# A change to a kernel

A Trainium2 kernel in raw Bass. Each change is traced through the code before it is run; then its result is given, and at the end why.

## The kernel

This version passes the check below. Parts that the changes do not touch are left out, as marked.

~~~python
import itertools
from contextlib import ExitStack
import concourse.bass as bass
from concourse import mybir
ALU = mybir.AluOpType
ACT = mybir.ActivationFunctionType
F32 = mybir.dt.float32
F32R = mybir.dt.float32r
BF16 = mybir.dt.bfloat16
U32 = mybir.dt.uint32
P = 128
# ... lines 12 to 17 stand in the diff
EXPONENT = 0x7F800000
# ... lines 19 to 36 stand in the diff
def number_jobs():
    found = {}
    for k, users in enumerate(BANKS):
        before, fills = None, 0
        for job in users:
            fills += job[0] not in ("inter", "down")
# ... lines 43 to 49 stand in the diff
    CONV = HID + 2 * NS
    I = gate_w.shape[1]
    TAPS = 4
    NT = S // P
    NN = NB * NT
    NC = S // LC
    KT = DIM // P
    NM = HID // P
    NV = CONV // P
    NI = I // P
    NG = H // 2
    GM = NG // NM
    SH = S // 2
    NP = NI * 2 * NB
# ... lines 64 to 66 left out
    with ExitStack() as ctx:
        def sb(name, shape, dt=F32):
            return ctx.enter_context(nc.sbuf_tensor(name, shape, dt))
# ... lines 70 to 81 stand in the diff
        heads = sb("heads", [P, 2])
        dscale = sb("dscale", [P, DIM])
        half_gscale = sb("half_gscale", [P, NI])
        guscale = sb("guscale", [P, NI])
# ... lines 86 to 98 left out
        xn = sb("xn", [P, NT, DIM])
        xn_hi = sb("xn_hi", [P, NB, KT, S], F32R)
        xn_lo = sb("xn_lo", [P, NB, KT, S], F32R)
# ... lines 102 to 123 stand in the diff
        sq2 = sb("sq2", [P, 2, P])
# ... lines 125 to 131 left out
        at = list(itertools.accumulate((0, NV * TAPS, NV, NM, NM, NI, NI, 1, 1)))
        convw = par[:, at[0]:at[1]].rearrange("p (v k) -> p v k", k=TAPS)
        convb, normw, dcol, gscale, uscale, dt_bias, a_log = (par[:, at[i]:at[i + 1]] for i in range(1, 8))
        mix_flat = mix[:, :, :, :].rearrange("p n g t -> p (n g t)")
        wide = 2 * NS + H
        w_nat = {"bcdt": mix_flat[:, 0:KT * wide].rearrange("p (k c) -> p k c", k=KT),
                 "x": mix_flat[:, KT * wide:KT * (wide + HID)].rearrange("p (k c) -> p k c", k=KT),
# ... lines 139 to 146 stand in the diff
        up_nat = xbc_flat[:, KT * I:2 * KT * I]
        down_nat = sz[:, 1, :, :].rearrange("p m t -> p (m t)")[:, 0:KT * I]
        full = [sem(f"bank{i}_full") for i in range(8)]
        x_in = [sem(f"x_in{h}") for h in range(NN // 2)]
        w_in = {part: sem(f"w_{part}_in") for part in w_order}
# ... lines 152 to 155 left out
        masks_step, masks_ready = sem("masks_step"), sem("masks_ready")
        zeros_ready, half_ready = sem("zeros_ready"), sem("half_ready")
# ... lines 158 to 160 left out
        w_hi_ready, w_lo_ready, wo_ready = sem("w_hi_ready"), sem("w_lo_ready"), sem("wo_ready")
        expo_step, magic_ready, added, ffn_q_ready = (
            sem("expo_step"), sem("magic_ready"), sem("added"), sem("ffn_q_ready"))
        xn_hi_ready, xn_lo_ready = sem("xn_hi_ready"), sem("xn_lo_ready")
# ... lines 165 to 181 stand in the diff
            sem(n) for n in ("gate_ready", "fuse_ready", "hi_ready", "lo_ready", "down_done"))
        y_ready, square_ready, sq2_ready, sqsum_ready = (
            sem(n) for n in ("y_ready", "square_ready", "sq2_ready", "sqsum_ready"))
        ms_ready, rrms_ready, ffn_out, ffn_added, res_ready, stored = (
            sem(n) for n in ("ms_ready", "rrms_ready", "ffn_out", "ffn_added", "res_ready", "stored"))
        def wait_filled(eng, name, n=0):
            k, _, fills = JOB[name, n]
            eng.wait_ge(full[k], fills)
            return bank[k]
        def bank_of(name, n=0):
            return bank[JOB[name, n][0]]
# ... lines 193 to 199 left out
        def read_out(name, n):
            kind, _, i = name.rpartition("_")
            i = int(i) if i.isdigit() else 0
            return {
                "xn": lambda: (xn_lo_ready, n * KT + i + 1),
# ... lines 205 to 217 stand in the diff
                "out": lambda: (res_ready, n + 1),
# ... lines 219 to 221 left out
        def _(sp):
# ... lines 223 to 232 left out
            sp.dma_start(up_nat.rearrange("p (k i) -> p k i", i=I),
                         up_w.rearrange("(k p) i -> p k i", p=P)).then_inc(up_in, 16)
            sp.dma_start(w_nat["z"], w_z).then_inc(w_in["z"], 16)
            load_x(2)
            load_x(3)
# ... lines 238 to 273 stand in the diff
        def _(pool):
            pool.memset(ident[:, :], 0.0).then_inc(ident_zero, 1)
            pool.memset(minus_half[:, :], -0.5).then_inc(half_ready, 1)
            pool.memset(tri[:, :], 1.0).then_inc(masks_step, 1)
# ... lines 278 to 291 left out
            def round_weights(i, nat, q, arrived):
                pool.wait_ge(magic_ready, i + 1)
                pool.wait_ge(arrived, 16)
                pool.tensor_tensor(nat, nat, magic[i % 2], ALU.add).then_inc(added, 1)
# ... lines 296 to 311 stand in the diff
                pool.wait_ge(xdt_ready, n + 1)
                if n >= 2:
                    wait_states_made(pool, n - 2)
                pool.tensor_tensor(xw[:, n % 2, :].rearrange("p (h q) -> p h q", q=HP),
# ... lines 316 to 337 left out
            def zero_inter(b):
                if b:
                    wait_filled(pool, "y", b * NT - 2)
                pool.memset(inter[0:LC, b * NT % 2, :], 0.0).then_inc(inter_zero, 1)
            reciprocal_std(0)
# ... lines 343 to 363 stand in the diff
                k = NP // 2 + 2 * n
                if 0 < n < NN:
# ... lines 366 to 370 left out
                if 0 < n < NN - 1:
                    decayed_x(n + 1)
                if n:
# ... lines 374 to 381 stand in the diff
                    add_ffn(2)
# ... lines 383 to 390 left out
        def _(pe):
            def claim(name, n=0):
                k, before, _ = JOB[name, n]
                if before:
                    pe.wait_ge(*read_out(*before))
                return bank[k]
            def fill(name, n=0):
                return full[JOB[name, n][0]]
# ... lines 399 to 407 left out
            def in_projection(name, b, col):
                to = claim(name, b)
                ops = [(w, a, k) for w, a in ((w_hi, xn_hi), (w_lo, xn_hi), (w_hi, xn_lo)) for k in range(KT)]
                for n, (w, a, k) in enumerate(ops):
                    last = pe.matmul(to[:, :], w[:, k, col:col + P], a[:, b, k, :],
                                     start=(n == 0), stop=(n == len(ops) - 1))
                last.then_inc(fill(name, b), 1)
# ... lines 415 to 421 stand in the diff
                        last = pe.matmul(to[0:H, t * P:(t + 1) * P], part[:, t, :], tri[:, :],
                                         start=(n == 0), stop=(n == 2))
                last.then_inc(fill("csT", b), 1)
                to = claim("cs", b)
                for t in range(NT):
                    for n, part in enumerate(parts):
                        pe.matmul(to[:, t * H:(t + 1) * H], tri[:, :], part[:, t, :], start=(n == 0), stop=(n == 2))
                for t in range(NT):
                    for n, part in enumerate(parts):
                        pe.matmul(to[:, P + t * H:P + (t + 1) * H], suffix[:, :], part[:, t, :],
                                  start=(n == 0), stop=(n == 2))
                for c in range(NC):
                    for n, part in enumerate(parts):
                        last = pe.matmul(to[:, 2 * P + c * H:2 * P + (c + 1) * H], whole[:, c % 2, :],
                                         part[:, c // 2, :], start=(n == 0), stop=(n == 2))
                last.then_inc(fill("cs", b), 1)
# ... lines 438 to 444 left out
            def gate_up(k):
                h, i = divmod(k, NI)
                b, half = divmod(h, 2)
                if k == 0:
                    pe.wait_ge(ffn_q_ready, 2)
                to = claim("gu", k)
                for at, q in ((0, gate_q), (SH, up_q)):
                    for n, (part, kt) in enumerate([(part, kt) for kt in range(KT) for part in (xn_hi, xn_lo)]):
                        last = pe.matmul(to[:, at:at + SH], q[:, kt, i * P:(i + 1) * P],
                                         part[:, b, kt, half * SH:(half + 1) * SH],
                                         start=(n == 0), stop=(n == 2 * KT - 1))
                last.then_inc(fill("gu", k), 1)
# ... lines 457 to 468 left out
            def turn_tokens(n):
                b, t = divmod(n, NT)
                cols = slice(t * P, (t + 1) * P)
                to = claim("xtok", n)
# ... lines 473 to 490 stand in the diff
                for e in range(2):
                    if t or e:
                        c = 2 * n + e
                        pe.wait_ge(state_ready, states_before(c))
                        at = t * P + e * LC
                        pe.matmul(to[e * LC:(e + 1) * LC, :], xbc[:, b, 5, at:at + LC], state[:, c % 3, :],
                                  start=True, stop=True).then_inc(inter_done, 1)
            def within_chunks(n):
                b, t = divmod(n, NT)
                to = claim("y", n)
                if n == 0:
                    pe.wait_ge(diag_ready, NM)
                for m in range(NM):
                    pe.matmul(to[:, m * P:(m + 1) * P], diag_d[:, m, :], xbc[:, b, m, t * P:(t + 1) * P],
# ... lines 505 to 524 stand in the diff
                to = claim("out", n)
                if n == 0:
                    pe.wait_ge(wo_ready, NM)
# ... lines 528 to 576 left out
            for j in range(NP // 2):
# ... lines 578 to 586 left out
                    turn_dt(1)
# ... lines 588 to 615 stand in the diff
                    down(k + 1)
# ... lines 617 to 620 left out
        def _(act):
# ... lines 622 to 653 left out
            def w_out_normed():
                act.wait_ge(w_out_in, 16)
                for m in range(NM):
                    act.activation(woT[:, m, :], wo_nat[:, m, :], ACT.Copy,
                                   scale=normw[:, m:m + 1]).then_inc(wo_ready, 1)
            def diagonals():
                for m in range(NM):
                    act.activation(diag_d[:, m, :], ident[:, :], ACT.Copy, scale=dcol[:, m:m + 1]).then_inc(diag_ready, 1)
            def cs_by_head(b):
# ... lines 663 to 669 stand in the diff
                               ACT.Exp).then_inc(decays_ready, 1)
                act.activation(decay_out[:, b, :, :], src[:, P:2 * P].rearrange("p (t h) -> p t h", h=H),
                               ACT.Exp).then_inc(decays_ready, 1)
# ... lines 673 to 683 left out
            def gate(k):
                i = k % NI
                src = wait_filled(act, "gu", k)
                if k >= 3:
                    act.wait_ge(lo_ready, k - 2)
                if k < BY_TANH:
                    act.activation(fuse[:, k % 3, :], src[:, 0:SH], ACT.Silu,
                                   scale=gscale[:, i:i + 1]).then_inc(gate_ready, 1)
                else:
                    if k == BY_TANH:
                        act.wait_ge(half_scales_ready, 1)
                    act.activation(fuse[:, k % 3, :], src[:, 0:SH], ACT.Tanh,
                                   scale=half_gscale[:, i:i + 1]).then_inc(gate_ready, 1)
            def fuse_high(k):
                act.wait_ge(fuse_ready, k + 1)
                if k >= 3:
                    act.wait_ge(down_done, k - 2)
# ... lines 701 to 715 stand in the diff
                for e in range(2):
                    for j in range(2):
# ... lines 718 to 731 stand in the diff
                if n:
# ... lines 733 to 767 left out
            for j in range(NP // 2):
                if j:
                    gate(j + 2)
                if j + 2 < NV:
# ... lines 772 to 779 stand in the diff
                    fuse_high(j + 2)
                if 0 < j <= NV - NM:
                    silu_conv(NM + j - 1, 0)
                if NM <= j < NM + NV:
                    silu_conv(j - NM, 1)
                if j == NM:
# ... lines 786 to 791 stand in the diff
                    squares(n - 1)
# ... lines 793 to 820 stand in the diff
            def masks():
                dve.wait_ge(masks_step, 5)
                dve.memset(whole[0:LC, 0, :], 1.0).then_inc(masks_ready, 1)
# ... lines 824 to 832 stand in the diff
                    if t % 2 == 0:
# ... lines 834 to 893 left out
            def split_da(b):
# ... lines 895 to 901 left out
                dve.tensor_tensor(rest1[:, :, :], da, da_hi[:, :, :], ALU.subtract).then_inc(dtok_step, 1)
                dve.wait_ge(dtok_step, 3 * b + 2)
# ... lines 904 to 919 stand in the diff
                dve.wait_ge(dtok_ready, b + 1)
                if n >= 2:
                    dve.wait_ge(xdiag_ready, 4 * n - 4)
                    dve.wait_ge(xw_ready, n - 1)
# ... lines 924 to 939 stand in the diff
                src = wait_filled(dve, "s", c)
                new = state[:, (c + 1) % 3, :]
# ... lines 942 to 947 stand in the diff
                    dve.wait_ge(state_ready, n)
                    dve.tensor_tensor(new.rearrange("p (h q) -> p h q", q=HP),
                                      state[:, c % 3, :].rearrange("p (h q) -> p h q", q=HP),
                                      by_head(decay_all[:, b, c % NC, :], [P, H, HP]), ALU.mult).then_inc(state_scaled, 1)
                    dve.wait_ge(state_scaled, n - b)
                    dve.tensor_tensor(new, new, src[:, :], ALU.add).then_inc(state_ready, 1)
            def scale_inter(n):
                b, t = divmod(n, NT)
                if n >= 2:
                    wait_filled(dve, "y", n - 2)
                if t == 0:
                    dve.wait_ge(inter_zero, b + 1)
                dve.wait_ge(inter_done, states_before(2 * n + 1))
                rows = slice(LC if t == 0 else 0, P)
                count = P - rows.start
                src = bank_of("inter", n)
                dve.tensor_tensor(inter[rows, n % 2, :].rearrange("p (h q) -> p h q", q=HP),
                                  src[rows, :].rearrange("p (h q) -> p h q", q=HP),
                                  by_head(decay_in[rows, b, t, :], [count, H, HP]), ALU.mult).then_inc(inter_ready, 1)
# ... lines 967 to 971 left out
            def fuse_up(k):
# ... lines 973 to 975 left out
                if k >= BY_TANH:
                    scale = guscale
                    dve.scalar_tensor_tensor(out=fuse[:, k % 3, :], in0=fuse[:, k % 3, :], scalar=1.0,
                                             in1=src[:, 0:SH], op0=ALU.add, op1=ALU.mult).then_inc(tanh_applied, 1)
                    dve.wait_ge(tanh_applied, k - BY_TANH + 1)
                    dve.wait_ge(scales_ready, 1)
                dve.scalar_tensor_tensor(out=fuse[:, k % 3, :], in0=src[:, SH:2 * SH], scalar=scale[:, k % NI:k % NI + 1],
# ... lines 983 to 1002 stand in the diff
                src = wait_filled(dve, "y", n)
                dve.wait_ge(sz_ready, NM * (b + 1))
                dve.tensor_tensor(sz[:, b, :, cols], src[:, :].rearrange("p (m l) -> p m l", m=NM), sz[:, b, :, cols],
                                  ALU.mult).then_inc(y_ready, 1)
# ... lines 1007 to 1047 left out
            other_taps(0, 1, b=0)
# ... lines 1049 to 1055 stand in the diff
            fuse_up(0)
# ... lines 1057 to 1062 left out
            for j in range(NP // 2):
# ... lines 1064 to 1067 left out
                if j + 2 < NV:
                    other_taps(j + 2, b=1)
                if j == NM:
# ... lines 1071 to 1115 stand in the diff
    from concourse import mybir as _mybir
    from concourse.bass_utils import run_bass_kernel_spmd as _run
    of = {n.split("_", 1)[1]: _np.asarray(a) for n, a in inputs.items()}
    hid = of["attn_norm_w"].shape[0]
    h = of["attn_A_log"].shape[0]
    dim = of["attn_x"].shape[2]
# ... lines 1122 to 1125 left out
    params = _np.concatenate(
        [of["attn_conv_w"].reshape(-1, P, 4).transpose(1, 0, 2).reshape(P, -1), _by_partition(of["attn_conv_b"]),
         _by_partition(of["attn_norm_w"]), _by_partition(_np.repeat(of["attn_D"], hid // h)),
         _by_partition(of["ffn_gate_scale"]), _by_partition(of["ffn_up_scale"]), heads], axis=1)
# ... lines 1130 to 1135 stand in the diff
    nc = _bacc.Bacc("TRN2", target_bir_lowering=False, num_devices=1)
# ... lines 1137 to 1146 left out
~~~

## The check

Each version is built for the chip and then run in the instruction-level simulator with its race detector on. The run must end, and the outputs must be finite and agree with the reference within bounds. A version can fail by a data race, a semaphore race, a deadlock, NaN or inf, wrong values, a read of memory that it has not written, or a refusal by the build. The simulator fills memory that was never written with NaN and refuses most reads of bytes that still belong to an earlier tile. The race detector takes semaphore waits and drains, with what follows from them, as order. Queue order serves between TensorE's matmuls and transposes, except in the row-tile case below; on another engine it does not order a compute instruction's write after an earlier compute instruction's read, whatever the distance. It also counts as data races, when nothing orders them, two engines on one PSUM bank and 32-partition quadrant, reads included; two matmuls from different row tiles of one tiling mode into one bank and quadrant; and two Pool instructions in which different Q7 cores both read or both write the same 16 partitions, the cores being counted from each operand's start partition. A wait on an engine's compute instruction covers its earlier compute instructions. Most reads of SBUF or PSUM bytes last written under another tensor's name are refused, padding included.

## Change 1, to the kernel above

~~~diff
--- before.py
+++ after.py
@@ -12,6 +12,7 @@
 LC = 64
 NS = 128
 HP = 16
+SEG_ROWS = LC + 12
 LN_EPS = 1e-5
 RMS_EPS = 1e-6
 DT_MIN, DT_MAX = 0.001, 0.1
@@ -19,18 +20,22 @@
 E4M3_MIN_NORMAL = 2.0 ** -6
 ROUND_TO_E4M3 = 1.5 * 2.0 ** 20
 CONV_ORDER = (4, 5, 0, 1, 2, 3)
+def in_turn(*jobs):
+    return [job for group in itertools.zip_longest(*jobs) for job in group if job]
 BANKS = [
-    [("xn_0", 0), ("conv_3", 0), ("dtok", 1)] + [("xtok", n) for n in range(8)]
-    + [("squares", 7)],
-    [("xn_1", 0), ("csT", 0), ("z_1", 0)] + [("btcb", n) for n in range(8)],
+    [("xn_0", 0), ("conv_3", 0), ("dtok", 1), ("xtok", 0)]
+    + in_turn([("xtok", n + 1) for n in range(7)], [("inter", n) for n in range(8)]) + [("squares", 7)],
+    [("xn_1", 0), ("csT", 0), ("z_1", 0), ("btcb", 0), ("btcb", 1)]
+    + in_turn([("s", 2 * n) for n in range(8)], [("btcb", n + 2) for n in range(6)]),
     [("dt", 0), ("dtok", 0), ("cs", 0), ("z_2", 0)] + [("gu", k) for k in range(3, 14, 2)]
-    + [("s", c) for c in range(1, 16) if c % 8 != 7],
-    [("conv_4", 0), ("xn_0", 1), ("z_0", 0), ("gu", 1), ("conv_5", 1), ("conv_2", 1), ("z_1", 1), ("s", 0)]
-    + [("inter", n) for n in range(8)],
+    + [("seg", 4 * n + q) for n in range(8) for q in (1, 3)],
+    [("conv_4", 0), ("xn_0", 1), ("z_0", 0), ("gu", 1), ("conv_5", 1), ("conv_2", 1), ("z_1", 1)]
+    + [("seg", 4 * n + q) for n in range(8) for q in (0, 2)],
     [("conv_5", 0), ("xn_1", 1), ("dt", 1), ("z_3", 0), ("conv_0", 1), ("conv_3", 1), ("z_2", 1), ("cs", 1)]
     + [("y", n) for n in range(8)],
-    [("conv_0", 0), ("conv_4", 1), ("conv_1", 1), ("z_0", 1), ("z_3", 1), ("csT", 1)]
-    + [("out", n) for n in range(8)],
+    [("conv_0", 0), ("conv_4", 1), ("conv_1", 1), ("z_0", 1), ("z_3", 1), ("csT", 1), ("s", 1)]
+    + [job for n in range(1, 8) for job in (("s", 2 * n + 1), ("out", n - 1)) if job != ("s", 7) and job != ("s", 15)]
+    + [("out", 7)],
     [("conv_1", 0)] + [("gu", k) for k in range(0, 14, 2)] + [("gu", k) for k in range(14, 24)],
     [("conv_2", 0)] + [("down", h) for h in range(4)],
 ]
@@ -43,7 +48,7 @@
             found[job] = k, before, fills
             before = job
     return found
-def mamba_and_ffn_block(nc, x, w_bcdt, w_x, w_z, params, w_out_t, gate_w, up_w, down_w, down_scale, out):
+def mamba_and_ffn_block(nc, x, w_bcdt, w_x, w_z, params, w_out_t, seg_s, seg_l, gate_w, up_w, down_w, down_scale, out):
     NB, S, DIM = x.shape
     HID = w_z.shape[2]
     H = w_bcdt.shape[2] - 2 * NS
@@ -70,12 +75,11 @@
         def sem(name):
             return ctx.enter_context(nc.semaphore(name))
         bank = [ctx.enter_context(nc.psum_tensor(f"bank{i}", [P, 512], F32)) for i in range(8)]
-        cs_dram = nc.dram_tensor("cs_scratch", [NB, H, S], F32).ap()
+        cs_dram = nc.dram_tensor("cs_scratch", [NB, 3, H, S], BF16).ap()
         ident = sb("ident", [P, P])
         tri = sb("tri", [P, P], BF16)
         suffix = sb("suffix", [P, P], BF16)
         whole = sb("whole", [P, 2, P], BF16)
-        causal = sb("causal", [P, LC])
         ones = sb("ones", [P, 1])
         minus_half = sb("minus_half", [P, NT])
         par = sb("par", [P, params.shape[1]])
@@ -102,22 +106,23 @@
         xbc = sb("xbc", [P, NB, NV, S])
         sz = sb("sz", [P, NB, NM, S])
         dtA = sb("dtA", [P, S])
-        csT = sb("csT", [H, S])
+        cs_parts = sb("cs_parts", [H, 3, S], BF16)
+        cs_rest = sb("cs_rest", [H, S])
+        at_s = [sb(f"at_s{i}", [SEG_ROWS, NG, P], BF16) for i in range(2)]
+        at_l = [sb(f"at_l{i}", [SEG_ROWS, NG, P], BF16) for i in range(2)]
         dtok = sb("dtok", [P, NB, NT, H])
         rest1 = sb("rest1", [P, NT, H])
         da_hi = sb("da_hi", [P, NT, H], BF16)
         da_mid = sb("da_mid", [P, NT, H], BF16)
         da_lo = sb("da_lo", [P, NT, H], BF16)
-        cs_s = sb("cs_s", [P, NB, NG, NC])
         decay_in = sb("decay_in", [P, NB, NT, H])
         decay_out = sb("decay_out", [P, NB, NT, H])
         decay_all = sb("decay_all", [P, NB, NC, H])
-        cbm = sb("cbm", [P, 2, 2, LC])
-        mix = sb("mix", [P, 3, NG, P])
+        mix = sb("mix", [P, 2, NG, P])
         xdiag = sb("xdiag", [P, 2, 2, HID])
         xdt = sb("xdt", [P, 2, HID])
         xw = sb("xw", [P, 2, HID])
-        btok = sb("btok", [P, 2, 2, NS])
+        btcb = sb("btcb", [P, 2, 2 * P])
         state = sb("state", [P, 3, HID])
         inter = sb("inter", [P, 2, HID])
         square = sb("square", [P, NM, P])
@@ -139,8 +144,8 @@
                  "z": mix_flat[:, KT * (wide + HID):KT * (wide + 2 * HID)].rearrange("p (k c) -> p k c", k=KT)}
         w_cols = {"bcdt": slice(2 * HID, 2 * HID + wide), "x": slice(HID, 2 * HID), "z": slice(0, HID)}
         w_order = ("bcdt", "x", "z")
-        wo_nat = mix_flat[:, 11 * DIM:11 * DIM + 2 * HID].rearrange("p (m o) -> p m o", o=DIM)
-        magic = [mix_flat[:, 11 * DIM + 2 * HID:11 * DIM + 2 * HID + KT * I],
+        wo_nat = mix_flat[:, KT * (wide + 2 * HID):KT * (wide + 2 * HID) + 2 * HID].rearrange("p (m o) -> p m o", o=DIM)
+        magic = [state[:, :, :].rearrange("p c q -> p (c q)")[:, 0:KT * I],
                  xdiag[:, :, :, :].rearrange("p n e q -> p (n e q)")[:, 0:KT * I]]
         xbc_flat = xbc[:, 1, :, :].rearrange("p v t -> p (v t)")
         gate_nat = xbc_flat[:, 0:KT * I]
@@ -165,17 +170,17 @@
         dt_exp, dt_ln, dt_clipped, da_ready = sem("dt_exp"), sem("dt_ln"), sem("dt_clipped"), sem("da_ready")
         a_exp, a_neg = sem("a_exp"), sem("a_neg")
         dtok_ready, dtok_step, da_split = sem("dtok_ready"), sem("dtok_step"), sem("da_split")
-        csT_ready, cs_stored, decays_ready, cs_s_ready = (
-            sem(n) for n in ("csT_ready", "cs_stored", "decays_ready", "cs_s_ready"))
-        cs_spread = [sem(f"cs_spread{i}") for i in range(3)]
+        cs_high, cs_rest_ready, cs_mid, cs_split, cs_stored, decays_ready = (
+            sem(n) for n in ("cs_high", "cs_rest_ready", "cs_mid", "cs_split", "cs_stored", "decays_ready"))
+        seg_static = [sem(f"seg_static{i}") for i in range(2)]
+        seg_rows = [sem(f"seg_rows{i}") for i in range(2)]
         tap_done, tap_step, conv_done, silu_done, sz_ready = (
             sem(n) for n in ("tap_done", "tap_step", "conv_done", "silu_done", "sz_ready"))
-        cbm_ready, xdt_ready, xdiag_ready, xw_ready, btok_ready, diag_ready = (
-            sem(n) for n in ("cbm_ready", "xdt_ready", "xdiag_ready", "xw_ready", "btok_ready", "diag_ready"))
+        xdt_ready, xdiag_ready, xw_ready, btcb_ready, diag_ready = (
+            sem(n) for n in ("xdt_ready", "xdiag_ready", "xw_ready", "btcb_ready", "diag_ready"))
         state_scaled, state_ready, inter_done, inter_zero, inter_ready = (
             sem(n) for n in ("state_scaled", "state_ready", "inter_done", "inter_zero", "inter_ready"))
-        seg_ready, seg_capped, seg_exp, mix_ready = (
-            sem("seg_ready"), sem("seg_capped"), sem("seg_exp"), sem("mix_ready"))
+        seg_exp, mix_ready = sem("seg_exp"), sem("mix_ready")
         half_scales_ready, scales_ready, tanh_applied = (
             sem(n) for n in ("half_scales_ready", "scales_ready", "tanh_applied"))
         gate_ready, fuse_ready, hi_ready, lo_ready, down_done = (
@@ -205,13 +210,14 @@
                 "dt": lambda: (dt_exp, n + 1),
                 "conv": lambda: (conv_done, n * NV + CONV_ORDER.index(i) + 1),
                 "dtok": lambda: (dtok_step, 3 * n + 2),
-                "cs": lambda: (cs_s_ready, 4 * n + 4),
-                "csT": lambda: (csT_ready, n + 1),
+                "cs": lambda: (decays_ready, 3 * n + 3),
+                "csT": lambda: (cs_rest_ready, n + 1),
                 "z": lambda: (sz_ready, n * NM + i + 1),
                 "gu": lambda: (fuse_ready, n + 1),
                 "down": lambda: (ffn_out, 2 * n + 2),
                 "xtok": lambda: (xdt_ready, n + 1),
-                "btcb": lambda: (cbm_ready, 4 * n + 4),
+                "btcb": lambda: (btcb_ready, n + 1),
+                "seg": lambda: (mix_ready, n + 1),
                 "s": lambda: (state_ready, states_before(n) + 1),
                 "inter": lambda: (inter_ready, n + 1),
                 "y": lambda: (y_ready, n + 1),
@@ -238,36 +244,42 @@
             sp.dma_start(down_nat.rearrange("p (k i) -> p k i", i=DIM),
                          down_w.rearrange("(k p) i -> p k i", p=P)).then_inc(down_in, 16)
             sp.dma_start(dscale[:, :], down_scale.partition_broadcast(P)).then_inc(down_scale_in, 16)
+            for i in range(2):
+                sp.dma_start(at_s[i][:, :, :].rearrange("p g t -> p (g t)").bitcast(U32), seg_s).then_inc(seg_static[i], 16)
+                sp.dma_start(at_l[i][:, :, :].rearrange("p g t -> p (g t)").bitcast(U32), seg_l).then_inc(seg_static[i], 16)
             def store_cs(b):
-                sp.wait_ge(csT_ready, b + 1)
-                sp.dma_start(cs_dram[b], csT[:, :]).then_inc(cs_stored, 16)
-            def spread_cs(n):
+                sp.wait_ge(cs_split, b + 1)
+                sp.dma_start(cs_dram[b].rearrange("k h t -> h k t"), cs_parts[:, :, :]).then_inc(cs_stored, 16)
+            def load_cs(n):
                 b, t = divmod(n, NT)
                 sp.wait_ge(cs_stored, 16 * (b + 1))
-                if n >= 3:
-                    wait_filled(sp, "y", n - 3)
-                elif n == 0:
-                    sp.wait_ge(w_lo_ready, 3 * KT)
-                elif n == 1:
-                    sp.wait_ge(wo_ready, NM)
-                    sp.wait_ge(ffn_q_ready, 3)
-                for j in range(2):
-                    src = bass.AP(tensor=cs_dram.tensor, offset=(b * H + j) * S + t * P,
-                                  ap=[[0, LC], [2 * S, NG], [1, P]])
-                    sp.dma_start(mix[j * LC:(j + 1) * LC, n % 3, :, :], src).then_inc(cs_spread[n % 3], 16)
+                if n < 2:
+                    sp.wait_ge(seg_static[n], 32)
+                else:
+                    wait_filled(sp, "seg", 4 * (n - 2) + 2)
+                    wait_filled(sp, "seg", 4 * (n - 2) + 3)
+                for i in range(2):
+                    rows = slice(LC + 3 * i, LC + 3 * (i + 1))
+                    sp.dma_start(at_l[n % 2][rows, :, :],
+                                 bass.AP(tensor=cs_dram.tensor, offset=(b * 3 * H + i) * S + t * P,
+                                         ap=[[H * S, 3], [2 * S, NG], [1, P]])).then_inc(seg_rows[n % 2], 16)
+                    rows = slice(LC + 6 + 3 * i, LC + 9 + 3 * i)
+                    sp.dma_start(at_s[n % 2][rows, :, :].rearrange("p g (j s) -> p (g j) s", j=2),
+                                 bass.AP(tensor=cs_dram.tensor, offset=b * 3 * H * S + t * P + i * LC,
+                                         ap=[[H * S, 3], [S, H], [1, LC]])).then_inc(seg_rows[n % 2], 16)
             def store(n):
                 b, t = divmod(n, NT)
                 sp.wait_ge(res_ready, n + 1)
                 sp.dma_start(out[b, t * P:(t + 1) * P, :], x_sb[:, n, :]).then_inc(stored, 16)
             store_cs(0)
-            for n in range(3):
-                spread_cs(n)
+            load_cs(0)
+            load_cs(1)
             store_cs(1)
-            for n in range(3, NN):
-                spread_cs(n)
-                if n >= 5:
-                    store(n - 5)
-            for n in range(NN - 5, NN):
+            for n in range(2, NN):
+                load_cs(n)
+                if n >= 3:
+                    store(n - 3)
+            for n in range(NN - 3, NN):
                 store(n)
             sp.wait_ge(stored, 16 * NN)
         @block.gpsimd
@@ -296,16 +308,10 @@
                 pool.wait_ge(added, i + 1)
                 pool.tensor_tensor(q[:, :, :].rearrange("p k i -> p (k i)"), nat, magic[i % 2],
                                    ALU.subtract).then_inc(ffn_q_ready, 1)
-            def segments(n, parts=(0, 1)):
-                b, t = divmod(n, NT)
-                pool.wait_ge(cs_spread[n % 3], 32 * (n // 3 + 1))
-                pool.wait_ge(cs_s_ready, 4 * (b + 1))
-                for part in parts:
-                    gs = slice(part * NG // 2, (part + 1) * NG // 2)
-                    seg = mix[:, n % 3, gs, :].rearrange("p g (e l) -> p g e l", l=LC)
-                    at_s = cs_s[:, b, gs, 2 * t:2 * t + 2]
-                    pool.tensor_tensor(seg, at_s.unsqueeze(3).broadcast_to([P, NG // 2, 2, LC]), seg,
-                                       ALU.subtract).then_inc(seg_ready, 1)
+            def cs_low(b):
+                pool.wait_ge(cs_mid, b + 1)
+                pool.tensor_tensor(cs_parts[:, 2, :], cs_rest[:, :], cs_parts[:, 1, :],
+                                   ALU.subtract).then_inc(cs_split, 1)
             def decayed_x(n):
                 b, t = divmod(n, NT)
                 pool.wait_ge(decays_ready, 3 * (b + 1))
@@ -343,21 +349,19 @@
             round_weights(0, gate_nat, gate_q, gate_in)
             reciprocal_std(1)
             round_weights(1, up_nat, up_q, up_in)
+            cs_low(0)
             round_weights(2, down_nat, down_q, down_in)
             pool.memset(xdiag[:, :, :, :], 0.0).then_inc(zeros_ready, 1)
-            pool.memset(btok[:, :, :, :], 0.0).then_inc(zeros_ready, 1)
             zero_inter(0)
             for j in range(NP // 2):
                 fuse_low(j)
                 if j == NI + 1:
                     add_ffn(0)
                     add_ffn(1)
-                if j in (NI - 1, NI):
-                    segments(0, (j - NI + 1,))
                 if j == NI + 2:
                     decayed_x(0)
-                if j in (NI + 3, NI + 4):
-                    segments(1, (j - NI - 3,))
+                if j == NI + 5:
+                    cs_low(1)
             fuse_low(NP // 2)
             fuse_low(NP // 2 + 1)
             for n in range(NN + 1):
@@ -374,8 +378,6 @@
                     reciprocal_rms(n - 1)
                 if k + 3 < NP:
                     fuse_low(k + 3)
-                if n + 2 < NN:
-                    segments(n + 2)
                 if n == NT - 1:
                     zero_inter(1)
                 if n == 1:
@@ -415,7 +417,7 @@
             parts = (da_hi, da_mid, da_lo)
             def sums_of_da(b):
                 to = claim("csT", b)
-                pe.wait_ge(masks_ready, 7)
+                pe.wait_ge(masks_ready, 5)
                 pe.wait_ge(da_split, b + 1)
                 for t in range(NT):
                     for n, part in enumerate(parts):
@@ -473,18 +475,33 @@
                 for m in range(NM):
                     last = turn(to[:, m * P:(m + 1) * P], xbc[:, b, m, cols], P)
                 last.then_inc(fill("xtok", n), 1)
+            def tokens_of_b(n):
+                b, t = divmod(n, NT)
+                cols = slice(t * P, (t + 1) * P)
                 to = claim("btcb", n)
                 turn(to[:, 0:P], xbc[:, b, 4, cols], P)
-                pe.matmul(to[:, P:2 * P], xbc[:, b, 4, cols], xbc[:, b, 5, cols],
-                          start=True, stop=True).then_inc(fill("btcb", n), 1)
-            def chunk_state(c):
-                n, e = divmod(c, 2)
-                to = claim("s", c)
-                if e == 0:
-                    pe.wait_ge(btok_ready, 2 * n + 2)
-                    pe.wait_ge(xw_ready, n + 1)
-                pe.matmul(to[:, :], btok[:, n % 2, e, :], xw[:, n % 2, :], start=True,
-                          stop=True).then_inc(fill("s", c), 1)
+                for e in range(2):
+                    at = t * P + e * LC
+                    last = pe.matmul(to[:, P + e * LC:P + (e + 1) * LC],
+                                     xbc[:, b, 4, at:at + LC].unsqueeze(1).broadcast_to([P, 2, LC]),
+                                     xbc[:, b, 5, at:at + LC], start=True, stop=True)
+                last.then_inc(fill("btcb", n), 1)
+            def segments(n, q):
+                to = claim("seg", 4 * n + q)
+                if q == 0:
+                    pe.wait_ge(seg_rows[n % 2], 64 * (n // 2 + 1))
+                for i in range(GM):
+                    last = pe.matmul(to[:, i * P:(i + 1) * P], at_s[n % 2][:, GM * q + i, :],
+                                     at_l[n % 2][:, GM * q + i, :], start=True, stop=True)
+                last.then_inc(fill("seg", 4 * n + q), 1)
+            def chunk_states(n):
+                pe.wait_ge(btcb_ready, n + 1)
+                pe.wait_ge(xw_ready, n + 1)
+                for e in range(1 + (n % NT < NT - 1)):
+                    rows = slice(e * LC, (e + 1) * LC)
+                    to = claim("s", 2 * n + e)
+                    pe.matmul(to[:, :], btcb[rows, n % 2, 0:P], xw[rows, n % 2, :], start=True,
+                              stop=True).then_inc(fill("s", 2 * n + e), 1)
             def from_states(n):
                 b, t = divmod(n, NT)
                 to = claim("inter", n)
@@ -505,20 +522,19 @@
                               start=(m == 0), stop=False, skip_group_check=True)
                 pe.wait_ge(xdiag_ready, 4 * n + 4)
                 for m in range(NM):
-                    if m % 2 == 0:
-                        pe.wait_ge(mix_ready, 2 * n + m // 2 + 1)
+                    pe.wait_ge(mix_ready, 4 * n + m + 1)
                     for e in range(2):
                         for i in range(GM):
                             g = m * GM + i
                             at = m * P + e * LC
                             pe.matmul(to[32 * i:32 * (i + 1), at:at + LC],
                                       xdiag[:, n % 2, e, 32 * g:32 * (g + 1)],
-                                      mix[:, n % 3, g, e * LC:(e + 1) * LC],
+                                      mix[:, n % 2, g, e * LC:(e + 1) * LC],
                                       start=False, stop=False, skip_group_check=True)
                 pe.wait_ge(inter_ready, n + 1)
                 for m in range(NM):
                     last = pe.matmul(to[:, m * P:(m + 1) * P], inter[:, n % 2, m * P:(m + 1) * P], ident[:, :],
-                                     start=False, stop=True, skip_group_check=True)
+                                     start=False, stop=True, is_transpose=True, skip_group_check=True)
                 last.then_inc(fill("y", n), 1)
             def out_projection(n):
                 b, t = divmod(n, NT)
@@ -588,28 +604,43 @@
                 if j == NV:
                     pe.wait_ge(silu_done, NV)
                     turn_tokens(0)
+                    tokens_of_b(0)
+                if j == NV + 1:
+                    tokens_of_b(1)
+                if j == NV + 2:
+                    sums_of_da(1)
                 if j == NV + 4:
-                    sums_of_da(1)
-                if j == NV + 5:
-                    turn_tokens(1)
+                    segments(0, 0)
+            segments(0, 1)
             down(NP // 2 - 1)
+            segments(0, 2)
+            segments(0, 3)
             for n in range(NN):
                 k = NP // 2 + 2 * n
-                chunk_state(2 * n)
-                if n and n + 1 < NN:
+                chunk_states(n)
+                if n + 1 < NN:
+                    segments(n + 1, 0)
+                if k + 2 < NP:
+                    gate_up(k + 2)
+                if n + 1 < NN:
+                    segments(n + 1, 1)
                     if n + 1 == NT:
                         pe.wait_ge(silu_done, 2 * NV)
                     turn_tokens(n + 1)
-                if k + 2 < NP:
-                    gate_up(k + 2)
                 if n:
                     out_projection(n - 1)
+                if n + 1 < NN:
+                    segments(n + 1, 2)
                 if k < NP:
                     down(k)
-                if n % NT < NT - 1:
-                    chunk_state(2 * n + 1)
+                if n + 2 < NN:
+                    if n + 2 == NT:
+                        pe.wait_ge(silu_done, 2 * NV)
+                    tokens_of_b(n + 2)
                 if k + 3 < NP:
                     gate_up(k + 3)
+                if n + 1 < NN:
+                    segments(n + 1, 3)
                 if n:
                     sum_of_squares(n - 1)
                 if k < NP:
@@ -663,7 +694,9 @@
                 src = wait_filled(act, "csT", b)
                 if b:
                     act.wait_ge(cs_stored, 16 * b)
-                act.activation(csT[:, :], src[0:H, :], ACT.Copy).then_inc(csT_ready, 1)
+                act.activation(cs_parts[:, 0, :], src[0:H, :], ACT.Copy).then_inc(cs_high, 1)
+                act.wait_ge(cs_rest_ready, b + 1)
+                act.activation(cs_parts[:, 1, :], cs_rest[:, :], ACT.Copy).then_inc(cs_mid, 1)
             def decays(b):
                 src = wait_filled(act, "cs", b)
                 act.activation(decay_in[:, b, :, :], src[:, 0:P].rearrange("p (t h) -> p t h", h=H),
@@ -701,15 +734,13 @@
                 act.activation(fuse_hi[:, k % 3, :], fuse[:, k % 3, :], ACT.Copy).then_inc(hi_ready, 1)
             def b_tokens(n):
                 src = wait_filled(act, "btcb", n)
-                act.wait_ge(zeros_ready, 2)
                 if n >= 2:
+                    act.wait_ge(mix_ready, 4 * (n - 2) + 4)
                     wait_states_made(act, n - 2)
-                for e in range(2):
-                    rows = slice(e * LC, (e + 1) * LC)
-                    act.activation(btok[rows, n % 2, e, :], src[rows, 0:P], ACT.Copy).then_inc(btok_ready, 1)
+                act.activation(btcb[:, n % 2, :], src[:, 0:2 * P], ACT.Copy).then_inc(btcb_ready, 1)
             def spread_x(n):
                 act.wait_ge(xdt_ready, n + 1)
-                act.wait_ge(zeros_ready, 2)
+                act.wait_ge(zeros_ready, 1)
                 if n >= 2:
                     wait_filled(act, "y", n - 2)
                 pick = lambda ap: ap.rearrange("p (g j q) -> p g j q", j=2, q=HP)
@@ -718,14 +749,9 @@
                         act.activation(pick(xdiag[j * LC:(j + 1) * LC, n % 2, e, :])[:, :, j, :],
                                        pick(xdt[e * LC:(e + 1) * LC, n % 2, :])[:, :, j, :],
                                        ACT.Copy).then_inc(xdiag_ready, 1)
-            def cap_segments(n, part):
-                seg = mix[:, n % 3, part * NG // 2:(part + 1) * NG // 2, :]
-                act.wait_ge(seg_ready, 2 * n + part + 1)
-                act.activation(seg, seg, ACT.Relu).then_inc(seg_capped, 1)
-            def exp_segments(n, part):
-                seg = mix[:, n % 3, part * NG // 2:(part + 1) * NG // 2, :]
-                act.wait_ge(seg_capped, 2 * n + part + 1)
-                act.activation(seg, seg, ACT.Exp, scale=-1.0).then_inc(seg_exp, 1)
+            def exp_segments(n, q):
+                src = wait_filled(act, "seg", 4 * n + q)
+                act.activation(src[:, :], src[:, :], ACT.Exp).then_inc(seg_exp, 1)
             def squares(n):
                 b, t = divmod(n, NT)
                 act.wait_ge(y_ready, n + 1)
@@ -772,8 +798,6 @@
                     last_tap(j + 2, 1)
                 elif j in Z_STEPS:
                     silu_z(Z_STEPS.index(j), 1)
-                if j == NP // 2 - 2:
-                    cap_segments(0, 0)
                 if j == NP // 2 - 1:
                     exp_segments(0, 0)
                 if j:
@@ -786,6 +810,13 @@
                     diagonals()
                 if j == NV:
                     b_tokens(0)
+                if j == NV + 1:
+                    b_tokens(1)
+                if j == NV + 3:
+                    cs_by_head(1)
+            exp_segments(0, 1)
+            exp_segments(0, 2)
+            exp_segments(0, 3)
             for n in range(NN):
                 k = NP // 2 + 2 * n
                 if n:
@@ -793,28 +824,23 @@
                 if k + 2 < NP:
                     gate(k + 2)
                 if n == 0:
-                    cs_by_head(1)
                     decays(1)
-                    cap_segments(0, 1)
-                    exp_segments(0, 1)
                 if n + 1 < NN:
-                    b_tokens(n + 1)
+                    exp_segments(n + 1, 0)
+                    exp_segments(n + 1, 1)
                 if k + 2 < NP:
                     fuse_high(k + 2)
-                if n == 0:
-                    gate(k + 3)
-                    cap_segments(n + 1, 0)
-                    exp_segments(n + 1, 0)
                 if n + 1 < NN:
                     spread_x(n + 1)
-                if n and k + 3 < NP:
+                    exp_segments(n + 1, 2)
+                if n + 2 < NN:
+                    b_tokens(n + 2)
+                if k + 3 < NP:
                     gate(k + 3)
+                if n + 1 < NN:
+                    exp_segments(n + 1, 3)
                 if k + 3 < NP:
                     fuse_high(k + 3)
-                if n + 1 < NN:
-                    for part in range(n == 0, 2):
-                        cap_segments(n + 1, part)
-                        exp_segments(n + 1, part)
             squares(NN - 1)
         @block.vector
         def _(dve):
@@ -824,9 +850,6 @@
                 dve.memset(whole[LC:P, 1, :], 1.0).then_inc(masks_ready, 1)
                 dve.memset(tri[0:LC, LC:P], 0.0).then_inc(masks_ready, 1)
                 dve.memset(suffix[LC:P, 0:LC], 0.0).then_inc(masks_ready, 1)
-                for e in range(2):
-                    dve.tensor_copy(causal[e * LC:(e + 1) * LC, :],
-                                    tri[e * LC:(e + 1) * LC, e * LC:(e + 1) * LC]).then_inc(masks_ready, 1)
                 dve.memset(ones[:, :], 1.0).then_inc(masks_ready, 1)
             def layer_norm_stats(b):
                 for t in range(NT):
@@ -904,16 +927,12 @@
                 dve.tensor_copy(da_mid[:, :, :], rest1[:, :, :]).then_inc(dtok_step, 1)
                 dve.wait_ge(dtok_step, 3 * b + 3)
                 dve.tensor_tensor(da_lo[:, :, :], rest1[:, :, :], da_mid[:, :, :], ALU.subtract).then_inc(da_split, 1)
-            def chunk_sums(b):
-                src = bank_of("cs", b)
-                dve.wait_ge(decays_ready, 3 * (b + 1))
-                for j in range(2):
-                    for e in range(2):
-                        rows = slice(e * LC, (e + 1) * LC)
-                        pick = lambda ap: ap.rearrange("p t (g j) -> p t g j", j=2)[:, :, :, j]
-                        dve.tensor_copy(
-                            cs_s[j * LC:(j + 1) * LC, b, :, e:NC:2].rearrange("p g t -> p t g"),
-                            pick(src[rows, 0:P].rearrange("p (t h) -> p t h", t=NT))).then_inc(cs_s_ready, 1)
+            def cs_remainder(b):
+                src = bank_of("csT", b)
+                dve.wait_ge(cs_high, b + 1)
+                if b:
+                    dve.wait_ge(cs_split, b)
+                dve.tensor_tensor(cs_rest[:, :], src[0:H, :], cs_parts[:, 0, :], ALU.subtract).then_inc(cs_rest_ready, 1)
             def x_times_dt(n):
                 b, t = divmod(n, NT)
                 src = wait_filled(dve, "xtok", n)
@@ -924,16 +943,6 @@
                 dve.tensor_tensor(xdt[:, n % 2, :].rearrange("p (h q) -> p h q", q=HP),
                                   src[:, :].rearrange("p (h q) -> p h q", q=HP),
                                   by_head(dtok[:, b, t, :], [P, H, HP]), ALU.mult).then_inc(xdt_ready, 1)
-            def masked_cb(n):
-                dve.wait_ge(masks_ready, 7)
-                dve.wait_ge(btok_ready, 2 * n + 2)
-                src = bank_of("btcb", n)
-                for e in range(2):
-                    rows = slice(e * LC, (e + 1) * LC)
-                    for j in range(2):
-                        dve.tensor_tensor(cbm[j * LC:(j + 1) * LC, n % 2, e, :],
-                                          src[rows, P + e * LC:P + (e + 1) * LC], causal[rows, :],
-                                          ALU.mult).then_inc(cbm_ready, 1)
             def next_state(c):
                 first = c % NC == 0
                 b = c // NC
@@ -942,6 +951,8 @@
                 n = states_before(c)
                 if n >= 3:
                     dve.wait_ge(inter_done, n - 2)
+                if c == 0:
+                    dve.wait_ge(ffn_q_ready, 3)
                 if first:
                     dve.tensor_copy(new, src[:, :]).then_inc(state_ready, 1)
                 else:
@@ -983,20 +994,24 @@
                                          in1=fuse[:, k % 3, :], op0=ALU.mult, op1=ALU.mult).then_inc(fuse_ready, 1)
             def spread_x(n):
                 dve.wait_ge(xdt_ready, n + 1)
-                dve.wait_ge(zeros_ready, 2)
+                dve.wait_ge(zeros_ready, 1)
                 pick = lambda ap: ap.rearrange("p (g j q) -> p g j q", j=2, q=HP)
                 for e in range(2):
                     for j in range(2):
                         dve.tensor_copy(pick(xdiag[j * LC:(j + 1) * LC, n % 2, e, :])[:, :, j, :],
                                         pick(xdt[e * LC:(e + 1) * LC, n % 2, :])[:, :, j, :]).then_inc(xdiag_ready, 1)
-            def mix_tile(n, part):
-                if part == 0:
-                    dve.wait_ge(cbm_ready, 4 * n + 4)
-                dve.wait_ge(seg_exp, 2 * n + part + 1)
-                seg = mix[:, n % 3, part * NG // 2:(part + 1) * NG // 2, :]
-                cb = cbm[:, n % 2, :, :].rearrange("p e l -> p (e l)")
-                dve.tensor_tensor(seg, seg, cb.unsqueeze(1).broadcast_to([P, NG // 2, P]),
-                                  ALU.mult).then_inc(mix_ready, 1)
+            def mix_tile(n, q):
+                if q == 0:
+                    dve.wait_ge(btcb_ready, n + 1)
+                    if n == 0:
+                        dve.wait_ge(wo_ready, NM)
+                    if n >= 2:
+                        wait_filled(dve, "y", n - 2)
+                dve.wait_ge(seg_exp, 4 * n + q + 1)
+                cb = btcb[:, n % 2, P:2 * P]
+                dve.tensor_tensor(mix[:, n % 2, GM * q:GM * (q + 1), :],
+                                  bank_of("seg", 4 * n + q)[:, :].rearrange("p (g t) -> p g t", g=GM),
+                                  cb.unsqueeze(1).broadcast_to([P, GM, P]), ALU.mult).then_inc(mix_ready, 1)
             def gated(n):
                 b, t = divmod(n, NT)
                 cols = slice(t * P, (t + 1) * P)
@@ -1049,7 +1064,7 @@
             split_da(0)
             xn_low(1)
             magic_numbers(2, down_nat, down_in)
-            chunk_sums(0)
+            cs_remainder(0)
             other_taps(2, 3, b=0)
             time_steps(1)
             other_taps(4, b=0)
@@ -1071,45 +1086,55 @@
                     split_da(1)
                 if j == NV:
                     x_times_dt(0)
-                    masked_cb(0)
                 if j == NV + 1:
                     spread_x(0)
+                if j == NV + 3:
+                    cs_remainder(1)
+            for q in range(4):
+                mix_tile(0, q)
             for n in range(NN):
                 k = NP // 2 + 2 * n
                 if n:
                     gated(n - 1)
-                    mix_tile(n, 0)
                 if n == 0:
                     ffn_result(1)
                 next_state(2 * n)
+                if n % NT < NT - 1:
+                    next_state(2 * n + 1)
                 if n in (3, 6):
                     ffn_result(n // 3 + 1)
                 if k + 2 < NP:
                     fuse_up(k + 2)
-                if n == 0:
-                    mix_tile(0, 0)
-                    chunk_sums(1)
-                    scale_inter(0)
-                    mix_tile(0, 1)
                 if n + 1 < NN:
+                    mix_tile(n + 1, 0)
+                    mix_tile(n + 1, 1)
                     x_times_dt(n + 1)
-                    masked_cb(n + 1)
-                if n:
-                    mix_tile(n, 1)
-                if n % NT < NT - 1:
-                    next_state(2 * n + 1)
+                    mix_tile(n + 1, 2)
                 if n:
                     mean_square(n - 1)
                 if k + 3 < NP:
                     fuse_up(k + 3)
+                if n + 1 < NN:
+                    mix_tile(n + 1, 3)
+                scale_inter(n)
                 if n:
-                    scale_inter(n)
                     result(n - 1)
             gated(NN - 1)
             mean_square(NN - 1)
             result(NN - 1)
 def _by_partition(a):
     return a.reshape(-1, P).T
+def _segment_rows(np, h):
+    at_s = np.zeros((SEG_ROWS, 2, LC), np.float32)
+    at_l = np.zeros((SEG_ROWS, 2, LC), np.float32)
+    at_s[:LC] = np.eye(LC)[:, None, :]
+    at_l[:LC] = np.where(np.arange(LC)[:, None] > np.arange(LC), -1e30, 0.0)[:, None, :]
+    for i in range(2):
+        at_s[LC + 3 * i:LC + 3 * (i + 1), i] = 1.0
+        at_l[LC + 6 + 3 * i:LC + 9 + 3 * i, i] = -1.0
+    pack = lambda a: np.ascontiguousarray(
+        np.tile((a.reshape(SEG_ROWS, -1).view(np.uint32) >> 16).astype(np.uint16), (1, h // 2))).view(np.uint32)
+    return {"seg_s": pack(at_s), "seg_l": pack(at_l)}
 def kernel(**inputs):
     import numpy as _np
     import concourse.bacc as _bacc
@@ -1130,6 +1155,7 @@
     sent = {
         "x": of["attn_x"], "w_bcdt": w_t[:, :, 2 * hid:], "w_x": w_t[:, :, hid:2 * hid], "w_z": w_t[:, :, :hid],
         "params": params, "w_out_t": of["attn_W_out"].T.reshape(hid // P, P, dim).transpose(1, 0, 2),
+        **_segment_rows(_np, h),
         "gate_w": of["ffn_gate_w"], "up_w": of["ffn_up_w"], "down_w": of["ffn_down_w"],
         "down_scale": of["ffn_down_scale"],
     }
~~~

### Trace

1. The hunks, in order.
   - Constants and BANKS: `SEG_ROWS` = 76. Banks 0, 1, 2, 3 and 5 get new job orders.
   - Signature: inputs `seg_s`, `seg_l`.
   - Buffers: `cs_dram` in three BF16 parts; `cs_parts`, `cs_rest`, `at_s`, `at_l`, `btcb`. Two `mix` slots instead of three. `causal`, `cs_s`, `cbm`, `btok` and `csT` go.
   - Aliases: `wo_nat` moves in `mix`; `magic[0]` moves to `state`.
   - Semaphores and `read_out` are revised.
   - SP: static loads, `store_cs`, `load_cs`, store lag 3.
   - Pool: `cs_low` replaces `segments`; one zeros memset fewer.
   - PE: `tokens_of_b`, `segments`, `chunk_states`, four mix parts, `is_transpose=True` on the inter matmul, new schedule.
   - ACT: split of cs, `b_tokens`, exp in PSUM, schedule.
   - DVE: masks, `cs_remainder`, `next_state` wait, `mix_tile`, schedule.
   - Host: `_segment_rows`.

2. Sizes. `gu` runs to 23, so NP = 24, NI = 6, I = 768; NB = 2, NT = 4, NN = 8. `chunk` layout gives HID 512, H 32, NG 16, GM 4, NV 6, KT 2, DIM 256. `magic[0]` needs 1536 elements and `state` has 3·512 = 1536. `wo_nat` starts at 2·(288+1024) = 2624 and ends at 3648; `mix` has 4096. Both fit.

3. Do the segment rows give cs_t − cs_s? Rows 0 to 63 give eye times mask: −1e30 where s > l. Rows 64-66 are 1 in `at_s` for j = 0, with cs of head 2g in `at_l`; 67-69 serve j = 1. Rows 70-75 are −1 in `at_l` for chunk i, with `at_s` holding that chunk's cs at `t * P + i * LC`. The offsets `(b * 3 * H + i) * S` and `b * 3 * H * S` agree with [NB,3,H,S]. Masked entries become exp(−1e30) = 0, so the causal product survives without `Relu`. The packed array is [76, 2048] halves, or [76, 1024] words, as the bitcast tile. The declaration of the DRAM inputs is left out.

4. Do the DMA counts close? `seg_static[i]` gets 2·16 and is waited at 32 before rows 64 up are rewritten. `load_cs` posts four DMAs, 64, and PE waits `64 * (n // 2 + 1)`. Load 2 waits for fills of seg 2 and 3, whose PE instructions come after the wait for load 0, so its increments cannot meet the earlier threshold. Closed. `store_cs(1)` follows SP's own wait at 16, so the later `cs_stored >= 16` waits are already met.

5. The cs split. ACT writes part 0 and `cs_high`; DVE subtracts and posts `cs_rest_ready`; ACT writes part 1, `cs_mid`; Pool writes part 2, `cs_split`. For b = 1 ACT waits `cs_stored` 16 and DVE waits `cs_split` 1, which covers ACT's and Pool's reads of `cs_rest`. ACT and DVE read the bank one after the other. The next job waits `cs_rest_ready`. Whether DVE's work before `cs_remainder(0)` needs ACT beyond `cs_by_head(0)` depends on lines left out, as does `Z_STEPS` against `sums_of_da(1)` at j = 8.

6. Bank order against PE order. Bank 0: xtok0, xtok1, inter0, xtok2, inter1, up to xtok7, inter6, inter7. PE turns n+1 inside iteration n; the place of `from_states` is not printed. Bank 1: btcb0, btcb1, s0, btcb2, s2 ... btcb7, s12, s14; PE does `chunk_states(n)` then `tokens_of_b(n + 2)`. Bank 5: s1, s3, out0, s5, out1, out2, s9 ... out7; `chunk_states(n)` precedes `out_projection(n - 1)`. Banks 2 and 3 take odd and even q. These agree.

7. A wait cycle in trip n = 0? seg(1,0) needs `mix_ready` 3, given before the DVE loop. seg(1,2) needs 5: DVE `mix_tile(1,0)` after `fuse_up(14)`, which needs only gate(14). `tokens_of_b(2)` needs `state_ready` 1, early on DVE. ACT `spread_x(1)` needs xdt 2, which DVE gives before `mix_tile(1,2)`. seg(1,3) needs 6. DVE `scale_inter(0)` is last and needs inter_done 1, with inter0 claiming on xdt 2. No cycle.
   Trip n = 3: the next state is c = 6 alone; states_before is 6, so inter_done 4 is needed, made by trip 2. `mean_square(2)` follows `mix_tile(4,2)`, while PE's seg(4,3) needs only `mix_tile(4,1)`. Trip 7 has no segments. Fine.

8. State slots. c = 8 writes slot 0, last read by inter c = 6, the sixth; its own wait is only 5. Is that a race? `scale_inter(3)` on DVE in the previous trip waits for `states_before(7)` = 7, so it is ordered. c = 0 writes slot 1 where magic stood, behind `ffn_q_ready` 3, after the last Pool read.

9. `mix` reuse. `mix_tile(0, 0)` waits `wo_ready`; `w_lo_ready` is no longer waited. It also waits `seg_exp`, behind a PE fill that follows the projections using the w_hi and w_lo parts, so the reads of `w_nat` are ordered through PE. Slot n % 2 waits for y n−2. `btcb` slots wait `mix_ready` 4(n−2)+4 and the states of n−2.

10. Removed increments. `zeros_ready` now has one memset, with the printed waits at 1. `masks_ready` loses two causal copies: whole twice, tri, suffix, ones make 5, and PE waits 5.

11. Row tiles. `chunk_states` contracts over 64 rows: e = 0 always goes to bank 1, e = 1 always to bank 5. No bank sees two row tiles of the 64 mode. `segments` with 76 rows uses the full height. The column blocks of `tokens_of_b` share one group bank with disjoint columns, each a complete group, so cleared bits do no harm. The repeated stationary copy yields both j halves, M = 128.

12. The inter matmul as a transpose with `start=False`: does it still add? The Trainium skill's PSUM page says transposes of 1- or 2-byte elements never accumulate, and that an fp32 transpose sets the bits; it singles out only the narrow ones as never adding. `inter`, `ident` and the bank are F32, and inter.T @ ident is what the former matmul computed. This closes as likely, without a direct statement for fp32.

13. Exp in place in PSUM writes F32, which is legal. DVE `mix_tile` takes one PSUM and one SBUF input. Pool touches SBUF only. Growth is about 9 KiB (16 for at_*, 5 for cs, 2 for `btcb`, less about 14); the total cannot be formed.

14. No fault was met in the printed lines. The riskiest new access is the accumulating fp32 transpose into the y bank, closed only by F32 operands; next come the rewrites of `at_l` and `at_s`, closed by `wait_filled(sp, "seg", 4 * (n - 2) + 3)`. The residual risks are a cycle through unprinted ACT and DVE lines, and the transpose. The forecast is a pass.

Verdict before the run: it passes the check (chance of passing: 75 in 100).

### Result

The version was refused by the build.

~~~text
AssertionError: matmul: the stationary operand (lhsT) lowers to [[6144, 128], [0, 2], [1, 64]], which must be a [K, M] pattern with exactly one free dimension (got 3 dims including the partition dim); slice or rearrange lhsT so its free dims merge (the compiler back end: "RHS AP can only have one free dimension")
  line 1170, in kernel: mamba_and_ffn_block(nc, *args)
  line 392, in mamba_and_ffn_block: @block.tensor
  line 607, in _: tokens_of_b(0)
  line 485, in tokens_of_b: last = pe.matmul(to[:, P + e * LC:P + (e + 1) * LC],
~~~

## Trying a fix

The build refuses the matmul in `tokens_of_b(0)`: its stationary operand lowers to a partition dim [6144, 128] and two free dims, [0, 2] and [1, 64]. Change 1 brought this in with `.unsqueeze(1).broadcast_to([P, 2, LC])`, which repeats 64 tokens of B to get M = 128. A step of 0 followed by a run of 64 cannot merge into one free dim. A repair must still put the same product on both partition halves, for j = 0 and j = 1. Two matmuls with the plain 64-column slice, one into each half, do so, as `from_states` does with its halves. A repeated copy in SBUF would need a new buffer and waits. The other printed stationary operands have one free dim.

~~~diff
--- before.py
+++ after.py
@@ -483,7 +483,8 @@
                 for e in range(2):
                     at = t * P + e * LC
-                    last = pe.matmul(to[:, P + e * LC:P + (e + 1) * LC],
-                                     xbc[:, b, 4, at:at + LC].unsqueeze(1).broadcast_to([P, 2, LC]),
-                                     xbc[:, b, 5, at:at + LC], start=True, stop=True)
+                    for j in range(2):
+                        last = pe.matmul(to[j * LC:(j + 1) * LC, P + e * LC:P + (e + 1) * LC],
+                                         xbc[:, b, 4, at:at + LC],
+                                         xbc[:, b, 5, at:at + LC], start=True, stop=True)
                 last.then_inc(fill("btcb", n), 1)
             def segments(n, q):
~~~

Each stationary operand is now [128, 64] with one free dim, so the refusal goes. All four matmuls contract over 128 rows, so no two row tiles meet in the bank; their outputs are disjoint and each group is complete. The fill is still posted once, on the last matmul, and covers the earlier ones. The main remaining risk is a fault that the refusal hid, above all the accumulating fp32 transpose of `inter` or an order through left-out lines. Chance of passing: 70 in 100.

The patched version passed the check.

The run confirms that the refusal is gone and that no hidden fault fails the check; the patched version was not run on a chip. The patch cures the fault for the check: both halves of `btcb` still receive the product, and no wait is added. It gives up one wide matmul per chunk for two narrow ones. The accumulating fp32 transpose also passed as it stands.

## Why change 1 failed

The rule is in the message: a stationary operand is a [K, M] pattern with exactly one free dimension. Two free dims of more than one element each merge only if the outer step equals the inner step times the inner count; here that product is 64, and the repeat's step is 0. Before the change the matmul took the plain slice `xbc[:, b, 4, cols]`, a single run, and `masked_cb` on DVE placed the result on both halves.

On a chip. The build refuses this version, so no program exists and nothing reaches a chip.

The trace in hindsight. Step 11 went wrong. It says "The repeated stationary copy yields both j halves, M = 128", which settles the value computed and never asks whether the operand is legal. A zero-step dim serves on an elementwise operand such as `cb.unsqueeze(1).broadcast_to([P, GM, P])` on DVE, but that says nothing of `lhsT`. The other new stationary operands, `at_s[n % 2][:, GM * q + i, :]` and `btcb[rows, n % 2, 0:P]`, each keep one free dim, and that contrast was on the page.

Step 13 reviewed operands for ACT, DVE and Pool and left out those of PE. Step 14 then ranked the transpose as the riskiest access and missed this one. The patched version retains `is_transpose=True` on the inter matmul, so that doubt did not fail the check.

To carry over. When a change gives a matmul a broadcast or reshaped stationary operand, write out its step and count pairs and confirm that the free dims merge into one. A zero-step repeat that is accepted on a DVE input does not show that `lhsT` may have it.
